# Macaron block: MoE feed-forward, causal ALiBi attention, MoE feed-forward

A Trainium2 kernel in raw Bass, and a series of changes to it. Each change is traced through the code, then its result is given.

The kernel runs a routed feed-forward stage over four batches of 512 rows, then causal attention over 16 groups of four heads, then a second routed feed-forward stage; `X` stays in SBUF throughout. The PE does transposes, hidden layers, combines and scores into eight PSUM banks. ACT copies the high parts out of PSUM and applies Silu, Tanh and exponentials, while DVE subtracts the low parts, takes row maxima and accumulates into `X`. Pool does normalisation, routing, masks and the splitting of the maxima, and SP moves rows through a DRAM scratch and stores the output. Each engine has its own unrolled program, and explicit semaphores with running counts are the only order between engines.

## The inputs

The reference program's inputs, by name, type and shape:

~~~text
L0_attn_x: float32 [4, 512, 128]
L0_attn_Wq: float32 [128, 128]
L0_attn_Wk: float32 [128, 128]
L0_attn_Wv: float32 [128, 128]
L0_attn_Wo: float32 [128, 128]
L0_ffn_router_w: float32 [128, 8]
L0_ffn_w1: float32 [8, 128, 128]
L0_ffn_w2: float32 [8, 128, 128]
L0_ffn_shared_gate_up: float32 [128, 256]
L0_ffn_shared_down: float32 [128, 128]
L0_ffn_shared_gate_w: float32 [128, 1]
~~~

## The kernel

This version passes the check below. Parts that the changes do not touch are left out, as marked.

~~~python
import concourse.bass as bass
from concourse import mybir
from contextlib import ExitStack
def macaron_block(nc: bass.Bass, x, w1, w2, gate_up, down, router, wq, wk, wv, wo,
                  q_const, k_const, least, causal, ident, ident_b, out):
    f32, f32r, bf16 = mybir.dt.float32, mybir.dt.float32r, mybir.dt.bfloat16
    i32 = mybir.dt.int32
    ALU, ACT, AX = mybir.AluOpType, mybir.ActivationFunctionType, mybir.AxisListType
    P = 128
    B, S, D = x.shape
    E, _, F = w1.shape
    NT = S // P
    H, HD = 16, D // 16
    NP = H // 2
    GH = 4
    NG = H // GH
    C = E + 1
    PARTS = 3
    PROD = 6 * HD
    ROWS_S, ROWS_T = PROD + 6, PROD + 9
    VW = 32
    RW = 10
    EPS = 1e-5
    SPAN = P * (NT * (NT + 1) // 2)
    WID = [S - P * kt for kt in range(NT)]
    ctx = ExitStack()
    with ctx:
        def sb(name, shape, dt=f32):
            return ctx.enter_context(nc.sbuf_tensor(name, shape, dt))
        def sem(name):
            return ctx.enter_context(nc.semaphore(name))
        NW = E * F + 2 * F + 3 * D
# ... lines 33 to 40 left out
        X = sb("X", [P, B * NT, D])
        stats, mv, rstd = sb("stats", [P, NT, 6]), sb("mv", [P, NT, 2]), sb("rstd", [P, NT])
        vhalf, inverse_root = sb("vhalf", [P, NT]), sb("inverse_root", [P, NT])
        XN = sb("XN", [P, 2, NT, D])
        XH, XL = sb("XH", [P, 3, S], f32r), sb("XL", [P, 3, S], f32r)
# ... lines 46 to 57 left out
        QA = [sb(f"QA{i}", [P, NP, S], bf16) for i in range(2)]
        KA = [sb(f"KA{i}", [P, NP, S], bf16) for i in range(2)]
        VA = [sb(f"VA{i}", [P, NT, H, VW]) for i in range(2)]
# ... lines 61 to 63 left out
        smaxT = sb("smaxT", [GH * PARTS, 2, S], bf16)
        probs = [sb(f"probs{i}", [P, GH, SPAN]) for i in range(2)]
        OT = sb("OT", [P, S])
        rden = sb("rden", [P, NT, GH])
        AO = sb("AO", [P, NT, D])
        AT = sb("AT", [P, S])
        scratch = nc.dram_tensor("qk_scratch", [2, B, P, 6, S], bf16, kind="Internal").ap()
        banks = [ctx.enter_context(nc.psum_tensor(f"bank{i}", [P, S], f32)) for i in range(8)]
        Y_BANK, M0, M1 = banks[3:6], banks[6], banks[7]
        T_BANK, O_BANK, MISC = [banks[3], banks[4], banks[1]], banks[5], banks[6]
        ld_x = [sem(f"ld_x{b}") for b in range(B)]
        ld_w = [sem(f"ld_weights{k}") for k in range(5)]
        ld_mask, ld_c, ld_cf, ld_w2, ld_ac = sem("ld_mask"), sem("ld_c"), sem("ld_cf"), sem("ld_w2"), sem("ld_ac")
        w_high, w_split = sem("w_high"), sem("w_split")
        va_set = sem("va_set")
        mv_ready, root_ready = sem("mv_ready"), sem("root_ready")
        xn_ready, xt_ready, xh_ready, xl_ready = sem("xn_ready"), sem("xt_ready"), sem("xh_ready"), sem("xl_ready")
        lg_ready, shift_ready, ex_ready = sem("lg_ready"), sem("shift_ready"), sem("ex_ready")
        sm_ready, lead_ready, above_ready = sem("sm_ready"), sem("lead_ready"), sem("above_ready")
        coef_ready = sem("coef_ready")
        h_ready, act_ready, up_used = sem("h_ready"), sem("act_ready"), sem("up_used")
        y_ready, y_used = sem("y_ready"), sem("y_used")
        side_scaled, side_added, x_ffn3 = sem("side_scaled"), sem("side_added"), sem("x_ffn3")
        qk_ready, qk_high, qk_sub = sem("qk_ready"), sem("qk_high"), sem("qk_sub")
        mid_qk, parts_ready = sem("mid_qk"), sem("parts_ready")
        v_ready, v_sb = sem("v_ready"), sem("v_sb")
        scr_q, scr_k = sem("scr_q"), sem("scr_k")
        rows_ready = [[sem(f"rows_ready{i}_{g}") for g in range(NG)] for i in range(2)]
        aot_ready, at_sb, wo_ready, x_att = sem("aot_ready"), sem("at_sb"), sem("wo_ready"), sem("x_att")
        s_ready, s_used = sem("s_ready"), sem("s_used")
        nm3_ready, nmt_ready, nmt_sb = sem("nm3_ready"), sem("nmt_ready"), sem("nmt_sb")
        nm_rows = [sem("nm_rows0"), sem("nm_rows1")]
        t_ready, exp_done, masked = sem("t_ready"), sem("exp_done"), sem("masked")
        pv_ready, ot_sb, ott_ready, ott_used = sem("pv_ready"), sem("ot_sb"), sem("ott_ready"), sem("ott_used")
        stored = sem("stored")
        dve_chain, pool_chain = sem("dve_chain"), sem("pool_chain")
        block = ctx.enter_context(nc.Block())
        HID = E + 2
        LATER = (((0, 2), None), ((1, 0), (0, 3)), (None, (1, 1)), (None, (1, 2))), \
                (((2, 2), None), ((2, 3), None), (None, None), (None, None))
        XN_STEP = {2: 1}
        CUTS = ((0, 2 * F), (2 * F, 6 * F), (6 * F, (E + 2) * F), ((E + 2) * F, NW))
        NU = 10
        ORDER = ((0, 0), (0, 1), (0, 2), (1, 0), (0, 3), (1, 1), (1, 2), (1, 3), (2, 0), (2, 1), (2, 2), (2, 3))
        def ln_index(kind, b):
            return ORDER.index((kind, b))
        EARLY = 2 * NU
        EARLY_STEPS = {(2, 7): 1, (2, 8): 2, (3, 0): 2, (3, 1): 2, (3, 2): 1, (3, 3): 2, (3, 4): 2, (3, 5): 2,
                       (3, 6): 2, (3, 7): 2, (3, 8): 2}
        SIDE = tuple(C * (B - 1) + n for n in (1, 3, 5, 7))
        def y_count(i):
            return i - sum(s < i for s in SIDE)
        def score_bank(u):
            return banks[(2, 7)[u % 2]] if u < EARLY else banks[(2, 7, 0)[(u - EARLY) % 3]]
        def early_scores(j, n):
            first = sum(EARLY_STEPS[k] for k in EARLY_STEPS if k < (j, n))
            return [divmod(u, NU) for u in range(first, first + EARLY_STEPS.get((j, n), 0))]
        def h_slot(i):
            return i % (2 if B - 2 <= i // HID < B else 3)
        def h_previous(i):
            return max((k for k in range(max(0, i - 4), i) if h_slot(k) == h_slot(i)), default=None)
        def score_units(g):
            heads = [GH * g + k for k in (1, 0, 3, 2)]
            return ([[(0, h, 3)] for h in heads] + [[(3 * P, h, 0), (0, h, 2)] for h in heads]
                    + [[(0, h, 1), (2 * P, h + 2, 1)] for h in heads[:2]])
        def prob_units(g):
            heads = range(GH * g, GH * g + GH)
            return ([[(0, h, 0)] for h in heads] + [[(0, h, 3), (P, h, 1)] for h in heads]
                    + [[(0, h, 2), (2 * P, h + 2, 2)] for h in heads[:2]])
        POS = {0: 0, 3: 512, 1: 640, 2: 1024}
        NGT = B * NG
        STEPS = range(0, NGT + 1)
        QK_SCALE = (float(HD) ** -0.5, 1.0)
        XT_AT, VALUES_AT = {0: 2, 5: 3}, {4: 2, 8: 3}
        def projected_at(n, phase):
            return XT_AT.get(n + 1 - phase)
        OUT_SLOT = 7
        VALUE_SLOTS = ((0, 2), (1, 9))
        LAST_LN = 3
        XT_TAIL = ((NGT - 2, 4), (NGT - 1, 3))
        def batch_done(n):
            b, rest = divmod(n - 5, NG)
            return b if rest == 0 and 0 <= b < B else None
        @block.sync
        def _(sp):
            for t in (0, 1):
                sp.dma_start(X[:, t, :], x[0, t * P:(t + 1) * P, :]).then_inc(ld_x[0], 16)
            sp.dma_start(w_raw[:, 0:2 * F].rearrange("p (e f) -> p e f", f=F),
                         w1[0:2].rearrange("e d f -> d e f")).then_inc(ld_w[1], 16)
            sp.dma_start(w_raw[:, 2 * F:6 * F].rearrange("p (e f) -> p e f", f=F),
                         w1[2:6].rearrange("e d f -> d e f")).then_inc(ld_w[2], 16)
            sp.dma_start(w2_sb[:, 0:E, :], w2.rearrange("e f d -> f e d")).then_inc(ld_w2, 16)
            sp.dma_start(w_raw[:, 6 * F:E * F].rearrange("p (e f) -> p e f", f=F),
                         w1[6:E].rearrange("e d f -> d e f")).then_inc(ld_w[3], 16)
            sp.dma_start(w_raw[:, E * F:(E + 2) * F], gate_up).then_inc(ld_w[3], 16)
            sp.dma_start(w2_sb[:, E, :], down).then_inc(ld_w2, 16)
            for b in range(1, B):
                sp.dma_start(X[:, b * NT:(b + 1) * NT, :], x[b].rearrange("(t p) d -> p t d", p=P)).then_inc(ld_x[b], 16)
            for i, w in enumerate((wq, wk, wv)):
                sp.dma_start(w_raw[:, (E + 2) * F + i * D:(E + 2) * F + (i + 1) * D], w).then_inc(ld_w[4], 16)
            sp.dma_start(id_b[:, :], ident_b).then_inc(ld_ac, 16)
            sp.dma_start(wo_sb[:, :], wo).then_inc(ld_ac, 16)
            sp.dma_start(causal_sb[:, :], causal).then_inc(ld_mask, 16)
            for i in range(2):
                for par in range(2):
                    sp.dma_start(QA[i][64 * par + PROD:64 * par + PROD + 6, :, :], q_const[par]).then_inc(ld_ac, 16)
                    sp.dma_start(KA[i][64 * par + PROD:64 * par + PROD + 9, :, :], k_const[par]).then_inc(ld_ac, 16)
            def write_parts(b, i):
                sp.wait_ge(parts_ready, 2 * b + i + 1)
                part, dst = qk_parts[:, b % 2, i], scratch[i, b]
                if i == 0:
                    sp.dma_start(dst[:, 0:3, :], part[:, 0, :].unsqueeze(1).broadcast_to([P, 3, S])).then_inc(scr_q, 16)
                    sp.dma_start(dst[:, 3:5, :], part[:, 1, :].unsqueeze(1).broadcast_to([P, 2, S])).then_inc(scr_q, 16)
                    sp.dma_start(dst[:, 5, :], part[:, 2, :]).then_inc(scr_q, 16)
                else:
                    sp.dma_start(dst[:, 0:3, :], part[:, 0:3, :]).then_inc(scr_k, 16)
                    sp.dma_start(dst[:, 3:5, :], part[:, 0:2, :]).then_inc(scr_k, 16)
                    sp.dma_start(dst[:, 5, :], part[:, 0, :]).then_inc(scr_k, 16)
            def read_rows(G):
                b, g = divmod(G, NG)
                if b >= 2:
                    sp.wait_ge(t_ready, NU * (G - 2 * NG + 1))
                pairs = slice(GH // 2 * g, GH // 2 * (g + 1))
                for i, (scr, to) in enumerate(((scr_q, QA), (scr_k, KA))):
                    sp.wait_ge(scr, 48 * (b + 1))
                    rows = scratch[i, b].rearrange("(pair par d) s n -> par d s pair n", par=2, d=HD)
                    for par in range(2):
                        sp.dma_start(to[b % 2][64 * par:64 * par + PROD, pairs, :],
                                     rows[par][:, :, pairs, :].rearrange("d s pair n -> (d s) pair n")).then_inc(rows_ready[b % 2][g], 16)
            def maximum_rows(G):
                b, g = divmod(G, NG)
                sp.wait_ge(nmt_sb, G + 1)
                for hh in range(GH):
                    h = GH * g + hh
                    sp.dma_start(QA[b % 2][64 * (h % 2) + ROWS_S:64 * (h % 2) + ROWS_T, h // 2, :],
                                 smaxT[PARTS * hh:PARTS * (hh + 1), G % 2, :]).then_inc(nm_rows[G % 2], 16)
# ... lines 200 to 206 left out
            for n in STEPS:
                if 0 <= n + 1 < NGT:
                    maximum_rows(n + 1)
                if n + NG < NGT:
                    read_rows(n + NG)
                if (b := projected_at(n, 2)) is not None:
                    write_parts(b, 0)
                if (b := projected_at(n, 3)) is not None:
                    write_parts(b, 1)
            for b in range(B):
                sp.wait_ge(y_used, y_count(C * (B + b + 1)))
                sp.dma_start(out[b].rearrange("(t p) d -> p t d", p=P), X[:, b * NT:(b + 1) * NT, :]).then_inc(stored, 16)
            sp.wait_ge(stored, 16 * B)
        @block.gpsimd
        def _(pool):
            count = [0]
            def link(ins):
                count[0] += 1
                ins.then_inc(pool_chain, 1)
                pool.wait_ge(pool_chain, count[0])
            def inverse_deviation():
                link(nc.gpsimd.tensor_scalar(vhalf[:, :], mv[:, :, 1], EPS, None, ALU.add))
                return nc.gpsimd.tensor_tensor(rstd[:, :], vhalf[:, :], inverse_root[:, :], ALU.pow)
            def layer_norm(n, b):
                pool.wait_ge(mv_ready, n + 1)
                link(inverse_deviation())
                if n >= 2:
                    pool.wait_ge(xt_ready, n - 1)
                link(nc.gpsimd.tensor_tensor(XN[:, n % 2], X[:, b * NT:(b + 1) * NT, :],
                                             mv[:, :, 0:1].broadcast_to([P, NT, D]), ALU.subtract))
                nc.gpsimd.tensor_tensor(XN[:, n % 2], XN[:, n % 2], rstd[:, :].unsqueeze(2).broadcast_to([P, NT, D]),
                                        ALU.mult).then_inc(xn_ready, 1)
            def route(j):
                pool.wait_ge(sm_ready, j + 1)
                other = ex[:, :, :].unsqueeze(2).broadcast_to([P, NT, E, E])
                own = ex[:, :, :].unsqueeze(3).broadcast_to([P, NT, E, E])
                nc.gpsimd.tensor_tensor(lead[:, :, :, :], other, own, ALU.subtract).then_inc(lead_ready, 1)
                pool.wait_ge(above_ready, j)
                half = E // 2
                while half:
# ... lines 247 to 251 left out
                if j >= 2:
                    pool.wait_ge(y_used, y_count(C * (j - 1)))
                if j - 2 == B - 1:
                    pool.wait_ge(side_scaled, len(SIDE))
                nc.gpsimd.tensor_scalar(coef[:, j % 2, :, E], th[:, :], 1.0, 0.25, ALU.add, ALU.mult)
                nc.gpsimd.tensor_tensor(coef[:, j % 2, :, 0:E], kept[:, :, :],
                                        rsum[:, :].unsqueeze(2).broadcast_to([P, NT, E]), ALU.mult).then_inc(coef_ready, 1)
            def add_side(k):
                pool.wait_ge(side_scaled, k + 1)
                if k >= 2:
                    pool.wait_ge(side_added, k - 1)
                nc.gpsimd.tensor_tensor(side[:, 0], side[:, 0], side[:, 1 + (k - 1) % 2], ALU.add).then_inc(side_added, 1)
            def finish_ffn3():
                pool.wait_ge(side_added, len(SIDE) - 1)
                pool.wait_ge(y_used, y_count(C * B))
                xt = X[:, (B - 1) * NT:B * NT, :]
                nc.gpsimd.tensor_tensor(xt, xt, side[:, 0], ALU.add).then_inc(x_ffn3, 1)
            def ffn(kind):
                for b in range(B):
                    before, after = LATER[kind][b]
                    if kind == 0 and b == 2:
                        low_qk(0, 0)
                        low_qk(0, 1)
                    if before:
                        layer_norm(ln_index(*before), before[1])
                    if kind == 0 and b == B - 1:
                        split_smax(0)
                        low_qk(1, 0)
                        add_side(1)
                        low_qk(1, 1)
                        add_side(2)
                    if b + 1 < B:
                        route(B * kind + b + 1)
                    if after:
                        layer_norm(ln_index(*after), after[1])
                    if kind == 0 and b == B - 1:
                        add_side(3)
                        split_smax(1)
                        finish_ffn3()
            link(nc.gpsimd.memset(inverse_root[:, :], -0.5))
            pool.wait_ge(mv_ready, 1)
            inverse_deviation().then_inc(root_ready, 1)
            layer_norm(1, 1)
            for i in range(2):
                link(nc.gpsimd.memset(VA[i][:, :, :, :], 0.0))
            for i in range(2):
                nc.gpsimd.memset(VA[i][:, :, :, HD:HD + 1], 1.0).then_inc(va_set, 1)
            def low_qk(b, i):
                pool.wait_ge(mid_qk, 2 * b + i + 1)
                nc.gpsimd.tensor_tensor(qk_parts[:, b % 2, i, 2, :], qk_rest[:, i, :], qk_parts[:, b % 2, i, 1, :],
                                        ALU.subtract).then_inc(parts_ready, 1)
            def split_smax(G):
                pool.wait_ge(s_used, NU * (G + 1))
                if G >= 1:
                    pool.wait_ge(nmt_ready, G)
                m = smax[:, G % 2].rearrange("p h t -> p t h")
                r = smax_rest[:, :, :].rearrange("p h t -> p t h")
                link(nc.gpsimd.tensor_copy(smax3[:, :, :, 0], m))
                link(nc.gpsimd.tensor_tensor(r, m, smax3[:, :, :, 0], ALU.subtract))
                link(nc.gpsimd.tensor_copy(smax3[:, :, :, 1], r))
                nc.gpsimd.tensor_tensor(smax3[:, :, :, 2], r, smax3[:, :, :, 1], ALU.subtract).then_inc(nm3_ready, 1)
            def mask(G, tiles):
                for kt, need in tiles:
                    pool.wait_ge(exp_done, NU * G + need)
                    blk = probs[G % 2][:, :, POS[kt]:POS[kt] + P]
                    nc.gpsimd.affine_select(out=blk, in_=blk, compare_op=ALU.is_ge, fill=0.0, base=0,
                                            pattern=[[0, GH], [1, P]], channel_multiplier=-1).then_inc(masked, 1)
            ffn(0)
            for n in STEPS:
                if 0 <= n < NGT:
                    mask(n, ((0, 4), (3, 8), (1, 8)))
                for k in range(2):
                    if (b := projected_at(n, 2 + k)) is not None:
                        low_qk(b, k)
                if 0 <= n + 2 < NGT:
                    split_smax(n + 2)
                if 0 <= n < NGT:
                    mask(n, ((2, 10),))
                if n == LAST_LN:
                    layer_norm(ln_index(1, B - 1), B - 1)
                if n == NGT - 6:
                    layer_norm(ln_index(2, 0), 0)
                if n == NGT - 4:
                    layer_norm(ln_index(2, 1), 1)
            route(B)
            ffn(1)
        @block.scalar
        def _(ac):
            for t in (2, 3):
                ac.dma_start(X[:, t, :], x[0, t * P:(t + 1) * P, :]).then_inc(ld_x[0], 16)
            ac.dma_start(id_f[:, :], ident).then_inc(ld_c, 16)
            ac.dma_start(rt_raw[:, :], router).then_inc(ld_w[0], 16)
            ac.dma_start(least_lead[:, :, :], least.partition_broadcast(P)).then_inc(ld_cf, 16)
            def high_weights(k):
                ac.wait_ge(ld_w[k], 16 * (1, 1, 1, 2, 3)[k])
                if k == 0:
                    nc.scalar.activation(rt_parts[:, 0:RW], rt_raw[:, :], ACT.Copy).then_inc(w_high, 1)
                else:
                    c = slice(*CUTS[k - 1])
                    nc.scalar.activation(w_hi[:, c], w_raw[:, c], ACT.Copy).then_inc(w_high, 1)
            def split_xt(n):
                ac.wait_ge(xt_ready, n + 1)
                nc.scalar.activation(XH[:, n % 3, :], M0[:, :], ACT.Copy).then_inc(xh_ready, 1)
            def silu(i):
                j, n = divmod(i, C)
                ac.wait_ge(h_ready, HID * j + n + 1)
                if i >= 3:
                    ac.wait_ge(y_ready, i - 2)
                nc.scalar.activation(act[:, i % 3, :], banks[h_slot(HID * j + n)][:, :], ACT.Silu).then_inc(act_ready, 1)
            def router_silu(j):
                ac.wait_ge(shift_ready, j + 1)
                if j >= 1:
                    ac.wait_ge(coef_ready, j)
                nc.scalar.activation(th[:, :], lg[:, :, E],
                                     ACT.Tanh, scale=0.5).then_inc(ex_ready, 1)
                nc.scalar.activation(sl[:, :, :], shifted[:, :, :], ACT.Silu).then_inc(ex_ready, 1)
            def ffn(kind):
                for b in range(B):
                    j = B * kind + b
                    for n in range(C):
                        if j != B or n > 1:
                            silu(C * j + n)
                        if C * j + n - 1 in SIDE:
                            scale_side(SIDE.index(C * j + n - 1))
                        if b + 1 < B:
                            if n == XN_STEP.get(j, 0) + 1 and j != B:
                                split_xt(ln_index(2 * kind, b + 1))
                            if n == XN_STEP.get(j, 0) + 4:
                                router_silu(j + 1)
                        if j == B - 3 and n == 3:
                            high_weights(4)
                        if (j, n) in PROJECT_ACT:
                            part, *of = PROJECT_ACT[j, n]
                            part(*of)
                        if n == 3 and j == B:
                            copy_at(B - 1)
            def scale_side(k):
# ... lines 389 to 393 left out
                if k >= 3:
                    ac.wait_ge(side_added, k - 2)
                dst = side[:, 0 if k == 0 else 1 + (k - 1) % 2]
                for t in range(NT):
# ... lines 398 to 400 left out
            def high_qk(b, i):
                ac.wait_ge(qk_ready, 2 * b + i + 1)
                if b >= 2:
                    ac.wait_ge((scr_q, scr_k)[i], 48 * (b - 1))
                nc.scalar.activation(qk_parts[:, b % 2, i, 0, :], MISC[:, :], ACT.Copy, scale=QK_SCALE[i]).then_inc(qk_high, 1)
            def middle_qk(b, i):
                ac.wait_ge(qk_sub, 2 * b + i + 1)
                nc.scalar.activation(qk_parts[:, b % 2, i, 1, :], qk_rest[:, i, :], ACT.Copy).then_inc(mid_qk, 1)
            def values(b):
                ac.wait_ge(v_ready, b + 1)
                ac.wait_ge(va_set, 2)
                if b >= 2:
                    ac.wait_ge(pv_ready, NG * (b - 1))
                nc.scalar.activation(VA[b % 2][:, :, :, 0:HD],
                                     M0[:, :].rearrange("p (t h d) -> p t h d", t=NT, d=HD), ACT.Copy).then_inc(v_sb, 1)
            def exps(G, i):
                u = NU * G + i
                ac.wait_ge(t_ready, u + 1)
                if i == 0 and G >= 2:
                    ac.wait_ge(pv_ready, G - 1)
                a = prob_units(G % NG)[i]
                head = a[0][1] - GH * (G % NG)
# ... lines 423 to 430 left out
            def copy_smax(G):
                ac.wait_ge(nmt_ready, G + 1)
                if G >= 2:
                    ac.wait_ge(nm_rows[G % 2], 64 * (G // 2))
                nc.scalar.activation(smaxT[:, G % 2, :], MISC[0:GH * PARTS, 0:S // 2].bitcast(bf16), ACT.Copy).then_inc(nmt_sb, 1)
            def copy_out(G):
                ac.wait_ge(pv_ready, G + 1)
                if G >= 1:
                    ac.wait_ge(ott_ready, G)
                nc.scalar.activation(OT[:, :], O_BANK[:, :], ACT.Copy).then_inc(ot_sb, 1)
            def copy_at(b):
                ac.wait_ge(aot_ready, b + 1)
                if b >= 1:
                    ac.wait_ge(wo_ready, b)
                nc.scalar.activation(AT[:, :], M0[:, :], ACT.Copy).then_inc(at_sb, 1)
            PROJECT_ACT = {(1, 5): (split_xt, ln_index(1, 0)), (1, 7): (high_qk, 0, 0), (1, 8): (middle_qk, 0, 0),
                           (2, 0): (high_qk, 0, 1), (2, 1): (middle_qk, 0, 1),
                           (3, 3): (split_xt, ln_index(1, 1)), (3, 4): (high_qk, 1, 0), (3, 5): (middle_qk, 1, 0),
                           (3, 6): (copy_smax, 0), (3, 7): (high_qk, 1, 1), (3, 8): (middle_qk, 1, 1)}
            def load_table(k, function):
                nc.scalar.activation(table[:, k:k + 1], rt_raw[:, 0:1], function)
            ac.wait_ge(ld_w[0], 16)
            load_table(0, ACT.Silu)
            for k in range(2):
                high_weights(k)
            split_xt(0)
            for k in range(2, 4):
                high_weights(k)
            router_silu(0)
            ffn(0)
            load_table(1, ACT.Exp)
            for n in STEPS:
                for i in range(NU):
                    if 0 <= n < NGT:
                        exps(n, i)
# ... lines 466 to 492 left out
        def _(v):
            count = [0]
            def link(ins):
                count[0] += 1
                ins.then_inc(dve_chain, 1)
                v.wait_ge(dve_chain, count[0])
            def moments(kind, b):
                n = ln_index(kind, b)
                if n >= 1:
                    v.wait_ge(xn_ready, n)
                if kind == 0:
                    v.wait_ge(ld_x[b], 64 if b == 0 else 16)
                elif kind == 1:
                    v.wait_ge(y_used, y_count(C * (b + 1)))
                    if b == B - 1:
                        v.wait_ge(x_ffn3, 1)
                else:
                    v.wait_ge(x_att, b + 1)
                for t in range(NT):
                    i = nc.vector.bn_stats(stats[:, t, :], X[:, b * NT + t, :])
                link(i)
                for t in range(NT):
                    i = nc.vector.bn_aggr(mv[:, t, :], stats[:, t, :])
                i.then_inc(mv_ready, 1)
            def split_xt(n):
                v.wait_ge(xh_ready, n + 1)
                nc.vector.tensor_tensor(XL[:, n % 3, :], M0[:, :], XH[:, n % 3, :], ALU.subtract).then_inc(xl_ready, 1)
            halves = M1[:, 0:2 * RW * NT].rearrange("p (t a e) -> p t a e", a=2, e=RW)
            def router_shift(j):
                v.wait_ge(lg_ready, j + 1)
                if j >= 1:
                    v.wait_ge(ex_ready, 2 * j)
                link(nc.vector.tensor_copy(low[:, :, :], halves[:, :, 1, 0:C]))
                link(nc.vector.tensor_tensor(lg[:, :, :], halves[:, :, 0, 0:C], low[:, :, :], ALU.add))
                link(nc.vector.tensor_reduce(nmx[:, :], lg[:, :, 0:E], AX.X, ALU.max, negate=True))
                nc.vector.scalar_tensor_tensor(shifted[:, :, :], lg[:, :, 0:E], -1.0,
                                        nmx[:, :].unsqueeze(2).broadcast_to([P, NT, E]), ALU.add, ALU.add).then_inc(shift_ready, 1)
# ... lines 530 to 538 left out
            def route_above(j):
                v.wait_ge(lead_ready, j)
                nc.vector.tensor_tensor(above[:, :, :, :], lead[:, :, :, :],
                                        least_lead[:, :, :].unsqueeze(1).broadcast_to([P, NT, E, E]),
                                        ALU.is_gt).then_inc(above_ready, 1)
# ... lines 544 to 557 left out
            def gate_up(j):
                i = C * j + E
                v.wait_ge(act_ready, i + 1)
                v.wait_ge(h_ready, HID * (j + 1))
                if j >= 1:
                    v.wait_ge(y_ready, C * j)
                nc.vector.tensor_tensor(gated[:, :], act[:, i % 3, :], banks[h_slot(HID * j + E + 1)][:, :],
                                        ALU.mult).then_inc(up_used, 1)
            def accumulate(i):
                j, n = divmod(i, C)
                b = j % B
                v.wait_ge(y_ready, i + 1)
                if n == 0:
                    v.wait_ge(coef_ready, j + 1)
                    if j >= B:
                        v.wait_ge(x_att, b + 1)
                if i >= 1:
                    v.wait_ge(y_used, y_count(i))
                for t in range(NT):
                    m = nc.vector.scalar_tensor_tensor(X[:, b * NT + t, :], Y_BANK[i % 3][:, t * P:(t + 1) * P],
                                                       coef[:, j % 2, t, n:n + 1], X[:, b * NT + t, :], ALU.mult, ALU.add)
                m.then_inc(y_used, 1)
            def ffn(kind):
                for b in range(B):
                    j = B * kind + b
                    for n in range(C):
                        if n == C - 2:
                            gate_up(j)
                        if C * j + n not in SIDE:
                            accumulate(C * j + n)
                        if b + 1 < B:
                            late = XN_STEP.get(j, 0)
                            if n == late and j != B:
                                split_xt(ln_index(2 * kind, b + 1))
                            if n == late + 2:
                                router_shift(j + 1)
                            if n == late + 3:
                                route_exp(j + 1)
                            if n == min(late + 6, C - 1):
                                route_above(j + 1)
                        if n == 4 and j == B - 3:
                            low_weights(4)
                        if j == B and n == 0:
                            normalise(NGT - 1)
                        if j == B and n == 5:
                            add_attention(B - 1)
                        if (j, n) in PROJECT_DVE:
                            part, *of = PROJECT_DVE[j, n]
                            part(*of)
                        before, after = LATER[kind][b]
                        if before and n == 1:
                            moments(*before)
                        if after and n == 6:
                            moments(*after)
                        for G, i in early_scores(j, n):
                            maxima(G, i)
            def rest_qk(b, i):
                v.wait_ge(qk_high, 2 * b + i + 1)
                if b >= 1:
                    v.wait_ge(parts_ready, 2 * (b - 1) + i + 1)
                nc.vector.scalar_tensor_tensor(qk_rest[:, i, :], MISC[:, :], QK_SCALE[i], qk_parts[:, b % 2, i, 0, :],
                                               ALU.mult, ALU.subtract).then_inc(qk_sub, 1)
            def low_weights(k):
                v.wait_ge(w_high, k + 1)
                if k == 0:
                    nc.vector.tensor_tensor(rt_parts[:, RW:2 * RW], rt_raw[:, :], rt_parts[:, 0:RW], ALU.subtract).then_inc(w_split, 1)
                else:
                    c = slice(*CUTS[k - 1])
                    nc.vector.tensor_tensor(w_lo[:, c], w_raw[:, c], w_hi[:, c], ALU.subtract).then_inc(w_split, 1)
            def maxima(G, i):
                u = NU * G + i
# ... lines 629 to 653 left out
            def add_attention(b):
                v.wait_ge(wo_ready, b + 1)
                xt = X[:, b * NT:(b + 1) * NT, :]
                nc.vector.tensor_tensor(xt, xt, M0[:, :].rearrange("p (t d) -> p t d", t=NT), ALU.add).then_inc(x_att, 1)
            PROJECT_DVE = {(1, 4): (split_xt, ln_index(1, 0)), (1, 6): (rest_qk, 0, 0), (1, 8): (rest_qk, 0, 1),
                           (3, 2): (split_xt, ln_index(1, 1)), (3, 3): (rest_qk, 1, 0), (3, 7): (rest_qk, 1, 1)}
            moments(0, 0)
            v.wait_ge(root_ready, 1)
            for t in range(NT):
                i = nc.vector.tensor_scalar(XN[:, 0, t, :], X[:, t, :], mv[:, t, 0:1], rstd[:, t:t + 1],
                                            ALU.subtract, ALU.mult)
            i.then_inc(xn_ready, 1)
            low_weights(0)
            low_weights(1)
            split_xt(0)
            low_weights(2)
            moments(0, 1)
            router_shift(0)
            low_weights(3)
            route_exp(0)
            first_route()
            ffn(0)
            for n in STEPS:
                for i in range(NU):
# ... lines 678 to 703 left out
        def _(pe):
            def three_pass(dst, w_h, w_l, m_h, m_l):
                nc.tensor.matmul(dst, w_h, m_h, start=True, stop=False)
                nc.tensor.matmul(dst, w_h, m_l, start=False, stop=False)
                return nc.tensor.matmul(dst, w_l, m_h, start=False, stop=True)
            last_use = [None]
            def take_misc(used, value):
                if last_use[0]:
                    pe.wait_ge(*last_use[0])
                last_use[0] = (used, value)
            def transpose_xn(n, used, value):
                pe.wait_ge(xn_ready, n + 1)
                take_misc(used, value)
                for t in range(NT):
                    i = nc.tensor.transpose(M0[:, t * P:(t + 1) * P], XN[:, n % 2, t, :], id_f[:, :])
                i.then_inc(xt_ready, 1)
            def logits(j, n):
                pe.wait_ge(xl_ready, n + 1)
                if j >= 1:
                    pe.wait_ge(shift_ready, j)
                for t in range(NT):
                    c = slice(t * P, (t + 1) * P)
                    dst = M1[:, 2 * RW * t:2 * RW * (t + 1)]
                    nc.tensor.matmul(dst, XH[:, n % 3, c], rt_parts[:, :], start=True, stop=False)
                    i = nc.tensor.matmul(dst, XL[:, n % 3, c], rt_parts[:, :], start=False, stop=True)
                i.then_inc(lg_ready, 1)
            def hidden(j, n):
                i = HID * j + n
                ln = ln_index(2 * (j // B), j % B)
                if n == 0:
                    pe.wait_ge(xl_ready, ln + 1)
                if j == 0 and n in (0, 2, 6):
                    pe.wait_ge(w_split, {0: 2, 2: 3, 6: 4}[n])
# ... lines 737 to 742 left out
                c = slice(n * F, (n + 1) * F)
                three_pass(banks[h_slot(i)][:, :], w_hi[:, c], w_lo[:, c], XH[:, ln % 3, :], XL[:, ln % 3, :]).then_inc(h_ready, 1)
            def combine(j, n):
                i = C * j + n
# ... lines 747 to 750 left out
                if i >= 3:
                    if i - 3 in SIDE:
                        pe.wait_ge(side_scaled, SIDE.index(i - 3) + 1)
                    else:
                        pe.wait_ge(y_used, y_count(i - 2))
                if j == 0 and n == 0:
                    pe.wait_ge(ld_w2, 32)
                if j == B and n == 2:
                    pe.wait_ge(ot_sb, NGT)
                for t in range(NT):
                    r = slice(t * P, (t + 1) * P)
                    a = gated[:, r] if n == E else act[:, i % 3, r]
                    m = nc.tensor.matmul(Y_BANK[i % 3][:, r], a, w2_sb[:, n, :], start=True, stop=True)
                m.then_inc(y_ready, 1)
            def ffn(kind):
                for b in range(B):
                    j, ln = B * kind + b, ln_index(2 * kind, b)
                    if j == 0:
                        hidden(j, 0)
                        hidden(j, 1)
                    for n in range(C):
                        if n + 2 < HID:
                            hidden(j, n + 2)
                        elif b + 1 < B:
                            hidden(j + 1, 0)
                            hidden(j + 1, 1)
                        combine(j, n)
                        if b + 1 < B:
                            nxt, late = ln_index(2 * kind, b + 1), XN_STEP.get(j, 0)
                            if n == late and j != B:
                                transpose_xn(nxt, xl_ready, nxt + 1)
                            if n == late + 2:
                                logits(j + 1, nxt)
                        if (j, n) in PROJECT_PE:
                            if (j, n) == (1, 6):
                                pe.wait_ge(w_split, 5)
                            part, *of = PROJECT_PE[j, n]
                            part(*of)
                        for G, k in early_scores(j, n):
                            score_pair(G - 2, k)
                        if j == B:
                            if n == 0:
                                transpose_out(NGT - 1)
                            if n == 2:
                                transpose_ao(B - 1)
                            if n == 4:
                                output(B - 1)
            def project(b, i):
                ln = ln_index(1, b)
                pe.wait_ge(xl_ready, ln + 1)
                take_misc(qk_sub, 2 * b + i + 1)
                c = slice((E + 2) * F + i * D, (E + 2) * F + (i + 1) * D)
                three_pass(MISC[:, :], w_hi[:, c], w_lo[:, c], XH[:, ln % 3, :], XL[:, ln % 3, :]).then_inc(qk_ready, 1)
            def values(b):
                ln = ln_index(1, b)
# ... lines 806 to 860 left out
            def score_pair(n, i):
                t = scores_t_steps(n, i) if 0 <= n < NGT else iter((0, 0))
                s = score_steps(n + 2, i) if 0 <= n + 2 < NGT else iter((0, 0))
                for _ in range(2):
                    next(t)
                    next(s)
            PIECES = ((0, 0, 256), (0, 256, 512), (3, 384, 512), (1, 128, 512), (2, 256, 512))
            PIECE_SLOTS = (2, 3, 5, 6, 8)
# ... lines 869 to 884 left out
            def transpose_out(G):
                pe.wait_ge(ot_sb, G + 1)
                take_misc(ott_used, G + 1)
                for t in range(NT):
                    i = nc.tensor.transpose(MISC[:, t * P:(t + 1) * P], OT[:, t * P:(t + 1) * P], id_f[:, :])
                i.then_inc(ott_ready, 1)
            def transpose_ao(b):
                pe.wait_ge(ott_used, NG * (b + 1))
                take_misc(at_sb, b + 1)
                for t in range(NT):
                    i = nc.tensor.transpose(MISC[:, t * P:(t + 1) * P], AO[:, t, :], id_f[:, :])
                i.then_inc(aot_ready, 1)
            def output(b):
                take_misc(x_att, b + 1)
                for t in range(NT):
                    m = nc.tensor.matmul(MISC[:, t * P:(t + 1) * P], AT[:, t * P:(t + 1) * P], wo_sb[:, :], start=True, stop=True)
                m.then_inc(wo_ready, 1)
            ln0, ln1 = ln_index(1, 0), ln_index(1, 1)
            PROJECT_PE = {(1, 4): (transpose_xn, ln0, xl_ready, ln0 + 1), (1, 6): (project, 0, 0), (1, 8): (project, 0, 1),
                          (3, 2): (transpose_xn, ln1, xl_ready, ln1 + 1), (3, 3): (project, 1, 0), (3, 5): (transpose_smax, 0),
                          (3, 6): (project, 1, 1)}
            pe.wait_ge(ld_c, 16)
            transpose_xn(0, xl_ready, 1)
            pe.wait_ge(w_split, 1)
            logits(0, 0)
            ffn(0)
            pe.wait_ge(up_used, B)
            for n in STEPS:
                for i in range(NU):
                    if n == 0 and i == 0:
                        pe.wait_ge(y_used, y_count(C * B))
                        pe.wait_ge(side_scaled, len(SIDE))
                    score_pair(n, i)
# ... lines 918 to 948 left out
def kernel(**inputs):
# ... lines 950 to 955 left out
    H, S, E, P = 16, 512, 8, 128
    slopes = np.array([1.0 / ((2.0 ** 8) ** (1.0 / H)) ** (i + 1) for i in range(H)], np.float32)
    def parts(a):
        out, rest = [], np.asarray(a, np.float64)
        for _ in range(3):
            out.append(rest.astype(np.float32).astype(bf))
            rest = rest - out[-1].astype(np.float64)
        return out
# ... lines 964 to 984 left out
    for name, v in arrays.items():
        v = np.ascontiguousarray(v)
        data["in_" + name] = v
        args.append(nc.dram_tensor("in_" + name, v.shape, mybir.dt.from_np(v.dtype), kind="ExternalInput").ap())
    args.append(nc.dram_tensor("out_x", a["L0_attn_x"].shape, mybir.dt.float32, kind="ExternalOutput").ap())
# ... lines 990 to 993 left out
~~~

## The check

Each version is built for the chip and then run in the instruction-level simulator with its race detector on. The run must end, and the outputs must be finite and agree with the reference within bounds. A version can fail by a data race (a PSUM bank conflict among them), a semaphore race, a deadlock, NaN or inf, wrong values, a read of memory that it has not written, or a refusal by the build. The simulator fills memory that was never written with NaN and refuses most reads of bytes that still belong to an earlier tile.

## Change 1, to the kernel above

This one passes the check and is taken as given; a later change starts from it.

~~~diff
--- before.py
+++ after.py
@@ -78,6 +78,8 @@
         va_set = sem("va_set")
         mv_ready, root_ready = sem("mv_ready"), sem("root_ready")
         xn_ready, xt_ready, xh_ready, xl_ready = sem("xn_ready"), sem("xt_ready"), sem("xh_ready"), sem("xl_ready")
+        xn_half, xt_half, xh_half, xl_half = sem("xn_half"), sem("xt_half"), sem("xh_half"), sem("xl_half")
+        y_half, x_half = sem("y_half"), sem("x_half")
         lg_ready, shift_ready, ex_ready = sem("lg_ready"), sem("shift_ready"), sem("ex_ready")
         sm_ready, lead_ready, above_ready = sem("sm_ready"), sem("lead_ready"), sem("above_ready")
         coef_ready = sem("coef_ready")
@@ -99,6 +101,7 @@
         dve_chain, pool_chain = sem("dve_chain"), sem("pool_chain")
         block = ctx.enter_context(nc.Block())
         HID = E + 2
+        FIRST, SECOND = slice(0, S // 2), slice(S // 2, S)
         LATER = (((0, 2), None), ((1, 0), (0, 3)), (None, (1, 1)), (None, (1, 2))), \
                 (((2, 2), None), ((2, 3), None), (None, None), (None, None))
         XN_STEP = {2: 1}
~~~

## Change 2, on top of change 1

~~~diff
--- before.py
+++ after.py
@@ -70,6 +70,7 @@
         scratch = nc.dram_tensor("qk_scratch", [2, B, P, 6, S], bf16, kind="Internal").ap()
         banks = [ctx.enter_context(nc.psum_tensor(f"bank{i}", [P, S], f32)) for i in range(8)]
         Y_BANK, M0, M1 = banks[3:6], banks[6], banks[7]
+        X0_BANK, Y_LAST = banks[5], banks[0]
         T_BANK, O_BANK, MISC = [banks[3], banks[4], banks[1]], banks[5], banks[6]
         ld_x = [sem(f"ld_x{b}") for b in range(B)]
         ld_w = [sem(f"ld_weights{k}") for k in range(5)]
@@ -216,10 +217,16 @@
                     write_parts(b, 0)
                 if (b := projected_at(n, 3)) is not None:
                     write_parts(b, 1)
-            for b in range(B):
+            for b in range(B - 1):
                 sp.wait_ge(y_used, y_count(C * (B + b + 1)))
                 sp.dma_start(out[b].rearrange("(t p) d -> p t d", p=P), X[:, b * NT:(b + 1) * NT, :]).then_inc(stored, 16)
-            sp.wait_ge(stored, 16 * B)
+            last = out[B - 1].rearrange("(t p) d -> p t d", p=P)
+            t0, th_, t1 = (B - 1) * NT, (B - 1) * NT + NT // 2, B * NT
+            sp.wait_ge(x_half, 1)
+            sp.dma_start(last[:, 0:NT // 2, :], X[:, t0:th_, :]).then_inc(stored, 16)
+            sp.wait_ge(y_used, y_count(2 * B * C))
+            sp.dma_start(last[:, NT // 2:NT, :], X[:, th_:t1, :]).then_inc(stored, 16)
+            sp.wait_ge(stored, 16 * (B + 1))
         @block.gpsimd
         def _(pool):
             count = [0]
@@ -326,10 +333,10 @@
                 for k in range(2):
                     if (b := projected_at(n, 2 + k)) is not None:
                         low_qk(b, k)
+                if 0 <= n < NGT:
+                    mask(n, ((2, 10),))
                 if 0 <= n + 2 < NGT:
                     split_smax(n + 2)
-                if 0 <= n < NGT:
-                    mask(n, ((2, 10),))
                 if n == LAST_LN:
                     layer_norm(ln_index(1, B - 1), B - 1)
                 if n == NGT - 6:
@@ -456,7 +463,10 @@
             load_table(0, ACT.Silu)
             for k in range(2):
                 high_weights(k)
-            split_xt(0)
+            ac.wait_ge(xt_half, 1)
+            nc.scalar.activation(XH[:, 0, FIRST], M0[:, FIRST], ACT.Copy).then_inc(xh_half, 1)
+            ac.wait_ge(xt_ready, 1)
+            nc.scalar.activation(XH[:, 0, SECOND], X0_BANK[:, SECOND], ACT.Copy).then_inc(xh_ready, 1)
             for k in range(2, 4):
                 high_weights(k)
             router_silu(0)
@@ -569,7 +579,10 @@
             def accumulate(i):
                 j, n = divmod(i, C)
                 b = j % B
-                v.wait_ge(y_ready, i + 1)
+                if i == 2 * B * C - 1:
+                    v.wait_ge(y_half, 1)
+                else:
+                    v.wait_ge(y_ready, i + 1)
                 if n == 0:
                     v.wait_ge(coef_ready, j + 1)
                     if j >= B:
@@ -577,8 +590,13 @@
                 if i >= 1:
                     v.wait_ge(y_used, y_count(i))
                 for t in range(NT):
-                    m = nc.vector.scalar_tensor_tensor(X[:, b * NT + t, :], Y_BANK[i % 3][:, t * P:(t + 1) * P],
+                    if i == 2 * B * C - 1 and t == NT // 2:
+                        v.wait_ge(y_ready, i + 1)
+                    bank = Y_LAST if i == 2 * B * C - 1 and t >= NT // 2 else Y_BANK[i % 3]
+                    m = nc.vector.scalar_tensor_tensor(X[:, b * NT + t, :], bank[:, t * P:(t + 1) * P],
                                                        coef[:, j % 2, t, n:n + 1], X[:, b * NT + t, :], ALU.mult, ALU.add)
+                    if i == 2 * B * C - 1 and t == NT // 2 - 1:
+                        m.then_inc(x_half, 1)
                 m.then_inc(y_used, 1)
             def ffn(kind):
                 for b in range(B):
@@ -665,10 +683,15 @@
             for t in range(NT):
                 i = nc.vector.tensor_scalar(XN[:, 0, t, :], X[:, t, :], mv[:, t, 0:1], rstd[:, t:t + 1],
                                             ALU.subtract, ALU.mult)
+                if t == NT // 2 - 1:
+                    i.then_inc(xn_half, 1)
             i.then_inc(xn_ready, 1)
             low_weights(0)
             low_weights(1)
-            split_xt(0)
+            v.wait_ge(xh_half, 1)
+            nc.vector.tensor_tensor(XL[:, 0, FIRST], M0[:, FIRST], XH[:, 0, FIRST], ALU.subtract).then_inc(xl_half, 1)
+            v.wait_ge(xh_ready, 1)
+            nc.vector.tensor_tensor(XL[:, 0, SECOND], X0_BANK[:, SECOND], XH[:, 0, SECOND], ALU.subtract).then_inc(xl_ready, 1)
             low_weights(2)
             moments(0, 1)
             router_shift(0)
@@ -721,10 +744,14 @@
                     i = nc.tensor.transpose(M0[:, t * P:(t + 1) * P], XN[:, n % 2, t, :], id_f[:, :])
                 i.then_inc(xt_ready, 1)
             def logits(j, n):
-                pe.wait_ge(xl_ready, n + 1)
-                if j >= 1:
+                if j == 0:
+                    pe.wait_ge(xl_half, 1)
+                else:
+                    pe.wait_ge(xl_ready, n + 1)
                     pe.wait_ge(shift_ready, j)
                 for t in range(NT):
+                    if j == 0 and t == NT // 2:
+                        pe.wait_ge(xl_ready, 1)
                     c = slice(t * P, (t + 1) * P)
                     dst = M1[:, 2 * RW * t:2 * RW * (t + 1)]
                     nc.tensor.matmul(dst, XH[:, n % 3, c], rt_parts[:, :], start=True, stop=False)
@@ -763,7 +790,10 @@
                 for t in range(NT):
                     r = slice(t * P, (t + 1) * P)
                     a = gated[:, r] if n == E else act[:, i % 3, r]
-                    m = nc.tensor.matmul(Y_BANK[i % 3][:, r], a, w2_sb[:, n, :], start=True, stop=True)
+                    bank = Y_LAST if i == 2 * B * C - 1 and t >= NT // 2 else Y_BANK[i % 3]
+                    m = nc.tensor.matmul(bank[:, r], a, w2_sb[:, n, :], start=True, stop=True)
+                    if i == 2 * B * C - 1 and t == NT // 2 - 1:
+                        m.then_inc(y_half, 1)
                 m.then_inc(y_ready, 1)
             def ffn(kind):
                 for b in range(B):
@@ -907,7 +937,15 @@
                           (3, 2): (transpose_xn, ln1, xl_ready, ln1 + 1), (3, 3): (project, 1, 0), (3, 5): (transpose_smax, 0),
                           (3, 6): (project, 1, 1)}
             pe.wait_ge(ld_c, 16)
-            transpose_xn(0, xl_ready, 1)
+            pe.wait_ge(xn_half, 1)
+            take_misc(xl_ready, 1)
+            for t in range(NT):
+                if t == NT // 2:
+                    pe.wait_ge(xn_ready, 1)
+                i = nc.tensor.transpose((M0 if t < NT // 2 else X0_BANK)[:, t * P:(t + 1) * P], XN[:, 0, t, :], id_f[:, :])
+                if t == NT // 2 - 1:
+                    i.then_inc(xt_half, 1)
+            i.then_inc(xt_ready, 1)
             pe.wait_ge(w_split, 1)
             logits(0, 0)
             ffn(0)
~~~

The change splits the first transpose and the last combine into halves over two banks, stores the last batch in two parts, and swaps two Pool calls. Two things are to be checked: whether `silu` has finished reading `banks[0]` before the last `combine` writes `Y_LAST`, and whether the PE can issue all scores of group n without `nm3_ready` from `split_smax(n + 2)`.

The last `combine` has `i` = 71 (`B` = 4, `C` = 9), so `j` = 7 and `n` = 8 = `E`. There `h_slot` is `i % 3`: hidden 78 is the last in `banks[0]`, and hidden 79 goes to `banks[1]`. `silu(71)` reads `banks[0]` and raises `act_ready` to 72. `gate_up(7)` waits for 72 before it writes `gated`, and this `combine` multiplies `gated[:, r]`, a dependence already ordered in the passing version it starts from. The read of `banks[0]` is over by then. After `y_half` the DVE reads `banks[5]` while the PE writes `banks[0]`, so no bank is shared. At the start, the next PE write to `banks[5]` after the transposes is `combine(0, 2)`, behind `hidden(0, 0)`, which waits for `xl_ready` at 1.

`mask(n, ((2, 10),))` waits for `exp_done` at 10n+10, and `exps(n, 9)` waits for `t_ready` at 10n+10, from `score_pair(n, 9)`. `split_smax(n + 2)` waits for `s_used` at 10(n+3), whose tenth unit is `score_steps(n + 2, 9)`, stepped inside that same `score_pair(n, 9)`, where each `next(s)` follows a `next(t)`. Its `nm3_ready` increment therefore always follows the scores of group n, and no PE wait ahead of them can rest on it. On ACT, `PROJECT_ACT` copies only group 0's maxima before the steps, and SP's step n calls `maximum_rows(n + 1)`, so the copy for group n + 2 belongs to step n + 1, after `exps(n, 9)`. Masking first closes no circle.

Verdict: it passes the check.

Result: the version passed the check.

## Change 3, on top of change 2

~~~diff
--- before.py
+++ after.py
@@ -691,7 +691,7 @@
             v.wait_ge(xh_half, 1)
             nc.vector.tensor_tensor(XL[:, 0, FIRST], M0[:, FIRST], XH[:, 0, FIRST], ALU.subtract).then_inc(xl_half, 1)
             v.wait_ge(xh_ready, 1)
-            nc.vector.tensor_tensor(XL[:, 0, SECOND], X0_BANK[:, SECOND], XH[:, 0, SECOND], ALU.subtract).then_inc(xl_ready, 1)
+            nc.vector.tensor_tensor(XL[:, 0, SECOND], M0[:, SECOND], XH[:, 0, SECOND], ALU.subtract).then_inc(xl_ready, 1)
             low_weights(2)
             moments(0, 1)
             router_shift(0)
~~~

The change makes the subtraction that writes `XL[:, 0, SECOND]` read `M0[:, SECOND]` where it read `X0_BANK[:, SECOND]`. Two things are to be checked: whether no other engine accesses the bank of `M0` during that read, and whether `M0[:, SECOND]` then holds the transposed values from which `XH[:, 0, SECOND]` was made.

`M0` is `banks[6]`. When `v.wait_ge(xh_ready, 1)` passes, ACT has finished both copies and goes on to `high_weights(2)`, which touches only SBUF. The PE has finished its transposes, and the only matmuls it can run before `xl_ready` are the first two row tiles of `logits(0, 0)`, into `M1`, which is `banks[7]`. No other engine is in `banks[6]`, so the bank is free for the read.

The first transposes choose their bank by `(M0 if t < NT // 2 else X0_BANK)`. With `NT` = 4, `t` = 0 and 1 write columns 0 to 255 of `banks[6]`, and `t` = 2 and 3 write columns 256 to 511 of `banks[5]`. `XH[:, 0, SECOND]` was copied from `X0_BANK[:, SECOND]`. These transposes are the PE's first work, and the next user of `banks[6]` must pass `take_misc`, which waits for `xl_ready` at 1, the count this very subtraction gives.

So nothing has written columns 256 to 511 of `M0`. The subtraction reads never-written PSUM; on a chip it would form `XL` from whatever an earlier kernel left there.

Verdict: it reads memory that it has not written, or goes out of bounds.

Result: the version read memory that it had not written, or went out of bounds.

~~~text
RuntimeError: Attempt to read data for psum tensor bank6 (id: 7) accessed memory that's uninitialized
~~~

## Change 4, on top of change 2

~~~diff
--- before.py
+++ after.py
@@ -592,8 +592,7 @@
                 for t in range(NT):
                     if i == 2 * B * C - 1 and t == NT // 2:
                         v.wait_ge(y_ready, i + 1)
-                    bank = Y_LAST if i == 2 * B * C - 1 and t >= NT // 2 else Y_BANK[i % 3]
-                    m = nc.vector.scalar_tensor_tensor(X[:, b * NT + t, :], bank[:, t * P:(t + 1) * P],
+                    m = nc.vector.scalar_tensor_tensor(X[:, b * NT + t, :], Y_BANK[i % 3][:, t * P:(t + 1) * P],
                                                        coef[:, j % 2, t, n:n + 1], X[:, b * NT + t, :], ALU.mult, ALU.add)
                     if i == 2 * B * C - 1 and t == NT // 2 - 1:
                         m.then_inc(x_half, 1)
~~~

The change makes `accumulate` read `Y_BANK[i % 3]` for every row tile, the second half of the last combine included. Two things are to be checked: whether the bank read for `t >= NT // 2` at the last `i` is the one `combine` wrote for those tiles, and whether `y_half` and `y_ready` keep PE writes and DVE reads of one bank apart.

At the last `i`, 71, `combine` still selects `bank = Y_LAST if i == 2 * B * C - 1 and t >= NT // 2 else Y_BANK[i % 3]`. Row tiles 0 and 1 go to `Y_BANK[2]`, which is `banks[5]`, and row tiles 2 and 3 go to columns 256 to 511 of `banks[0]`. `accumulate` now reads `banks[5]` for all four. The last write to columns 256 to 511 of `banks[5]` is `combine` 68, since 69 and 70 use `banks[3]` and `banks[4]`. Index 68 is `j` = 7, `n` = 5. The bank read is not the bank written.

`y_half` comes from the matmul of `t` = 1. While the DVE reads `banks[5]` for `t` = 0 and 1, the PE writes `banks[0]`; the DVE then waits for `y_ready` at 72 before `t` = 2, and no PE write to `banks[5]` is left. The two engines stay apart, and every byte read was written.

So the second half takes expert 5's output, scaled by `coef[:, 1, t, 8:9]`, and the `gated` product in `banks[0]` is dropped. `X` of batch 3 is finite but wrong in rows 256 to 511.

Verdict: it gives wrong values.

Result: the version gave wrong values.

~~~text
output 0 (4, 512, 128): relative error 1.865e-01 (under 2e-2 is asked for); farthest at (3, 424, 37): 4.267968654632568 for -6.530739784240723
~~~

## Change 5, on top of change 2

~~~diff
--- before.py
+++ after.py
@@ -217,16 +217,10 @@
                     write_parts(b, 0)
                 if (b := projected_at(n, 3)) is not None:
                     write_parts(b, 1)
-            for b in range(B - 1):
+            for b in range(B):
                 sp.wait_ge(y_used, y_count(C * (B + b + 1)))
                 sp.dma_start(out[b].rearrange("(t p) d -> p t d", p=P), X[:, b * NT:(b + 1) * NT, :]).then_inc(stored, 16)
-            last = out[B - 1].rearrange("(t p) d -> p t d", p=P)
-            t0, th_, t1 = (B - 1) * NT, (B - 1) * NT + NT // 2, B * NT
-            sp.wait_ge(x_half, 1)
-            sp.dma_start(last[:, 0:NT // 2, :], X[:, t0:th_, :]).then_inc(stored, 16)
-            sp.wait_ge(y_used, y_count(2 * B * C))
-            sp.dma_start(last[:, NT // 2:NT, :], X[:, th_:t1, :]).then_inc(stored, 16)
-            sp.wait_ge(stored, 16 * (B + 1))
+            sp.wait_ge(stored, 16 * B)
         @block.gpsimd
         def _(pool):
             count = [0]
@@ -299,13 +293,13 @@
                         split_smax(1)
                         finish_ffn3()
             link(nc.gpsimd.memset(inverse_root[:, :], -0.5))
-            pool.wait_ge(mv_ready, 1)
-            inverse_deviation().then_inc(root_ready, 1)
-            layer_norm(1, 1)
             for i in range(2):
                 link(nc.gpsimd.memset(VA[i][:, :, :, :], 0.0))
             for i in range(2):
                 nc.gpsimd.memset(VA[i][:, :, :, HD:HD + 1], 1.0).then_inc(va_set, 1)
+            pool.wait_ge(mv_ready, 1)
+            inverse_deviation().then_inc(root_ready, 1)
+            layer_norm(1, 1)
             def low_qk(b, i):
                 pool.wait_ge(mid_qk, 2 * b + i + 1)
                 nc.gpsimd.tensor_tensor(qk_parts[:, b % 2, i, 2, :], qk_rest[:, i, :], qk_parts[:, b % 2, i, 1, :],
@@ -333,10 +327,10 @@
                 for k in range(2):
                     if (b := projected_at(n, 2 + k)) is not None:
                         low_qk(b, k)
+                if 0 <= n + 2 < NGT:
+                    split_smax(n + 2)
                 if 0 <= n < NGT:
                     mask(n, ((2, 10),))
-                if 0 <= n + 2 < NGT:
-                    split_smax(n + 2)
                 if n == LAST_LN:
                     layer_norm(ln_index(1, B - 1), B - 1)
                 if n == NGT - 6:
~~~

The change stores the last batch in one DMA, moves the `VA` memsets ahead of the first `inverse_deviation`, and puts `split_smax(n + 2)` before the last `mask`. Two things are to be checked: whether `y_used` at `y_count(2 * B * C)` implies both halves of the last batch in `X` are written, and whether every wait on `root_ready`, `nm3_ready` and `masked` can be met in the new Pool order.

`accumulate` runs for 72 indices less the four in `SIDE`, and each call raises `y_used` once, on its `t` = 3 instruction. `y_count(72)` is 68, so the count SP awaits for `b` = 3 is given by the last row tile of `i` = 71. Its tiles 0 to 2 stand before it on the DVE, a strict FIFO queue by the Trainium skill's PSUM page. Both halves of `X[:, 12:16, :]` are written, and four stores give the 64 that `stored` waits for. `x_half` is raised with no waiter.

The `VA` memsets wait only on Pool's own `pool_chain`. `mv_ready` at 1 comes from `moments(0, 0)`, which needs `ld_x[0]` at 64, so `root_ready` follows. In a step, `split_smax(n + 2)` needs `s_used` at 10(n+3), whose last scores are issued in `score_pair(n, 9)`. The last mask needs `exp_done` at 10n+10, hence that same call, so no PE wait on its `masked` increment can stand ahead of those scores. `nm3_ready` needs no such mask, and the tile order 0, 3, 1, 2 behind `masked` is kept. Within the steps the Pool order is again that of the kernel above, which passes.

Verdict: it passes the check.

Result: the version passed the check.
